# A change to a kernel

A Trainium2 kernel in raw Bass. Each change is traced through the code before it is run; then its result is given, and at the end why.

## The inputs

From the reference program:

~~~python
kernel_name = 'mk_xattn_ffn_d1_seqx_r4_cc21e9'
~~~

The reference program's inputs, by name, type and shape:

~~~text
x: float32 [32, 128, 1024]
ctx_4096: float32 [32, 128, 1024]
L0_xattn_Wq: float32 [128, 128]
L0_xattn_bq: float32 [128]
L0_xattn_Wk: float32 [128, 128]
L0_xattn_bk: float32 [128]
L0_xattn_Wv: float32 [128, 128]
L0_xattn_bv: float32 [128]
L0_xattn_Wo: float32 [128, 128]
L0_xattn_bo: float32 [128]
L0_ffn_gate_w: float32 [8, 1024]
L0_ffn_lora_A: float32 [8, 64, 1024]
L0_ffn_lora_B: float32 [8, 1024, 64]
~~~

## The kernel

This version passes the check below. Parts that the changes do not touch are left out, as marked.

~~~python
from contextlib import ExitStack
import numpy as np
import concourse.bass as bass
from concourse import mybir
F32 = mybir.dt.float32
F32R = mybir.dt.float32r
BF16 = mybir.dt.bfloat16
U32 = mybir.dt.uint32
ALU = mybir.AluOpType
ACT = mybir.ActivationFunctionType
AX_X = mybir.AxisListType.X
P = 128
T = 1024
BATCHES = 32
HEADS = 8
HD = P // HEADS
WINDOW = 16
PAD_LEFT = WINDOW // 2
QT = 16
KT = 32
TILES = T // QT
# ... lines 22 to 27 stand in the diff
PW = P // PAIRS
EXPERTS = 8
RANK = 64
ER = EXPERTS * RANK
FK = T // P
EK = ER // P
HALF = T // 2
ER2 = ER // 2
DW = ER + EXPERTS
D1 = ER2 + EXPERTS
EPS = 1e-5
SCALE = HD ** -0.5
MASKED = -1e30
# ... lines 41 to 43 left out
    def count(self, per, k):
        fixed = per * self.c + k
        return fixed if isinstance(self.j, int) and self.j == 0 else self.j * (2 * per) + fixed
# ... lines 47 to 54 left out
def build(nc, x, ctx, wqkvo, biases, down_w, up_w, ident_in, masks_in, consts_in, out):
    with ExitStack() as stack:
        def sb(name, shape, dt=F32):
            return stack.enter_context(nc.sbuf_tensor(name, shape, dt))
# ... lines 59 to 62 left out
        w_split = sb("w_split", [P, 2, 4 * P], F32R)
        down_split = sb("down_split", [P, 2, FK * DW], F32R)
        up_split = sb("up_split", [P, 2, EK * T], F32R)
        ident = sb("ident", [P, P])
        mask_rows = sb("mask_rows", [P, P], BF16)
        mask_cols = sb("mask_cols", [P, CW], BF16)
# ... lines 69 to 76 stand in the diff
        resid = [resid_pair[:, n * T:(n + 1) * T] for n in range(2)]
# ... lines 78 to 88 stand in the diff
        row_sum = sb("row_sum", [P, TILES])
        row_inv = sb("row_inv", [P, TILES])
        stats = sb("stats", [P, 2, 2, 6])
        moments = sb("moments", [P, 2, 2])
        var_eps = sb("var_eps", [P, 2])
        rstd = sb("rstd", [P, 2])
        shift = sb("shift", [P, 2])
        logits = sb("logits", [P, EXPERTS])
# ... lines 97 to 102 left out
        bank_a = psum("bank_a", T)
        bank_b = [psum(f"bank_b{m}", CW) for m in range(CHUNKS)]
        bank_c = psum("bank_c", T)
        small_in = sem("small_in")
        weights_in = [sem(f"weights_in{n}") for n in range(5)]
        weights_hi, weights_lo = sem("weights_hi"), sem("weights_lo")
        masks_ready, bq_ready = sem("masks_ready"), sem("bq_ready")
        pads_zero = sem("pads_zero")
        q_diag_zero, v_diag_zero = sem("q_diag_zero"), sem("v_diag_zero")
        raw_in = sem("raw_in")
        resid_in = [sem("resid_in0"), sem("resid_in1")]
        stored = [sem("stored0"), sem("stored1")]
        q_placed, v_placed = sem("q_placed"), sem("v_placed")
        q_done, k_done, v_done = sem("q_done"), sem("k_done"), sem("v_done")
        down_done, pv_done, ht_done = sem("down_done"), sem("pv_done"), sem("ht_done")
        scores_done, o_done = sem("scores_done"), sem("o_done")
        up_done, xt_done = sem("up_done"), sem("xt_done")
        q_out, k_out, v_out = sem("q_out"), sem("k_out"), sem("v_out")
        gap_exp, even_out, ht_hi = sem("gap_exp"), sem("even_out"), sem("ht_hi")
        exp_done, xt_hi = sem("exp_done"), sem("xt_hi")
        v_t_done, gate_step, h_done = sem("v_t_done"), sem("gate_step"), sem("h_done")
        attn_done, attn_hi = sem("attn_done"), sem("attn_hi")
        ln1_step, xn_done, xn_hi = sem("ln1_step"), sem("xn_done"), sem("xn_hi")
        ht_lo, max_done, shifted = sem("ht_lo"), sem("max_done"), sem("shifted")
        sum_done, inv_done, prob_t_done = sem("sum_done"), sem("inv_done"), sem("prob_t_done")
        x1_done, ln2_step, xn2_done = sem("x1_done"), sem("ln2_step"), sem("xn2_done")
        ctx_hi, result_done, xt_lo = sem("ctx_hi"), sem("result_done"), sem("xt_lo")
        attn_lo, rstd1, xn_lo = sem("attn_lo"), sem("rstd1"), sem("xn_lo")
        prob_done, rstd2, ctx_lo = sem("prob_done"), sem("rstd2"), sem("ctx_lo")
# ... lines 132 to 147 left out
                    step(*(Batch(j, first + u + d) for d in (1, 0, -1, -2)))
            for i in range(first + 2 * loops, BATCHES + 2):
                step(*(Batch(0, i + d) if 0 <= i + d < BATCHES else None for d in (1, 0, -1, -2)))
        @block.sync
        def _(sp):
# ... lines 153 to 158 stand in the diff
                sp.dma_start(bias[:], biases).then_inc(small_in, 16)
                sp.dma_start(prob[:, 0:P + CW], masks_in).then_inc(small_in, 16)
                sp.dma_start(ident[:], ident_in).then_inc(small_in, 16)
            def step(ahead, cur, prev, old):
                ahead_row, prev_row, old_row = (b and b.row(sp) for b in (ahead, prev, old))
                if ahead:
                    if ahead.c >= 1:
                        sp.wait_ge(ctx_lo, ahead.count(1, 0))
                    sp.dma_start(raw[:], x[ahead_row]).then_inc(raw_in, 16)
                    if ahead.c == 0:
                        constants()
                if prev:
                    if prev.c >= 2:
                        sp.wait_ge(stored[prev.parity], prev.turn(0))
# ... lines 173 to 178 stand in the diff
                    if ahead.c == 0:
                        load_piece(1)
                        load_piece(2)
                        load_piece(3)
                    if ahead.c == 1:
                        sp.wait_ge(weights_lo, 3)
                        load_piece(4)
                if cur:
                    if cur.c >= 1:
# ... lines 188 to 207 stand in the diff
            steps(sp, step)
            sp.wait_ge(stored[0], 16 * (BATCHES // 2))
            sp.wait_ge(stored[1], 16 * (BATCHES // 2))
        @block.tensor
        def _(pe):
            pe.wait_ge(weights_lo, 1)
# ... lines 214 to 219 left out
            def product(*operands):
                for n in range(3):
                    last = one_pass(n, *operands)
                return last
            def project_pass(n, bank, which, source):
# ... lines 225 to 353 stand in the diff
            def split_hi(n):
                _, exact, parts = pieces[n]
                act.wait_ge(weights_in[n], 16)
                nc.scalar.activation(parts[:, 0, :], exact, ACT.Copy).then_inc(weights_hi, 1)
            split_hi(0)
            act.wait_ge(small_in, 16 * 4)
            nc.scalar.activation(mask_rows[:], prob[:, 0:P], ACT.Copy).then_inc(masks_ready, 1)
# ... lines 361 to 428 stand in the diff
        @block.vector
        def _(dve):
            def split_lo(n):
                _, exact, parts = pieces[n]
                dve.wait_ge(weights_hi, n + 1)
                nc.vector.tensor_tensor(parts[:, 1, :], exact, parts[:, 0, :].bitcast(F32),
                                        ALU.subtract).then_inc(weights_lo, 1)
# ... lines 436 to 439 left out
            def layernorm_stats(which, source, semaphore, batch):
# ... lines 441 to 448 left out
                nc.vector.tensor_scalar(var_eps[:, which:which + 1], moments[:, which, 1:2], EPS, None,
                                        ALU.add).then_inc(semaphore, 1)
            def layernorm_shift(which, semaphore, batch):
                nc.vector.scalar_tensor_tensor(shift[:, which:which + 1], moments[:, which, 0:1], -1.0,
                                               rstd[:, which:which + 1], ALU.mult,
                                               ALU.mult).then_inc(semaphore, 1)
# ... lines 455 to 467 stand in the diff
                dve.wait_ge(gate_step, old.count(13, 3))
                fence(gate_step, 2)
                nc.vector.max_index(top_at[:], top[:], logits[:]).then_inc(gate_step, 1)
                dve.wait_ge(gate_step, old.count(13, 5))
                nc.vector.tensor_copy(top_atf[:], top_at[:, 0:2]).then_inc(gate_step, 1)
# ... lines 473 to 486 left out
                nc.vector.tensor_tensor(pick[:, 2, :], pick[:, 0, :], pick[:, 1, :],
                                        ALU.add).then_inc(gate_step, 1)
                dve.wait_ge(gate_step, old.count(13, 13))
            def weigh_experts(old, n):
                experts = slice(n * EXPERTS // 2, (n + 1) * EXPERTS // 2)
                dve.wait_ge(down_done, old.count(2, n + 1))
                if n == 0 and old.c >= 1:
# ... lines 494 to 505 stand in the diff
                if m >= 2 or cur.c >= 1:
                    dve.wait_ge(prob_t_done, cur.count(CHUNKS, m - 1))
                nc.vector.tensor_tensor(prob[:, m % 2 * CW:(m % 2 + 1) * CW].rearrange("p (n j) -> p n j", j=KT), scores,
                                        row_max[:, cols].unsqueeze(2).broadcast_to([P, CT, KT]),
                                        ALU.subtract).then_inc(shifted, 1)
            def weights_sum(cur, m):
                cols = slice(m * CT, (m + 1) * CT)
                dve.wait_ge(exp_done, cur.count(CHUNKS, m + 1))
                nc.vector.tensor_reduce(row_sum[:, cols],
                                        prob[:, m % 2 * CW:(m % 2 + 1) * CW].rearrange("p (n j) -> p n j", j=KT),
                                        AX_X, ALU.add).then_inc(sum_done, 1)
                dve.wait_ge(sum_done, cur.count(CHUNKS, m + 1))
                if m == 0 and cur.c >= 1:
                    dve.wait_ge(prob_done, cur.count(CHUNKS, 0))
# ... lines 520 to 527 stand in the diff
                y = resid[old.parity][:, n * HALF:(n + 1) * HALF]
                dve.wait_ge(up_done, old.count(2, n + 1))
# ... lines 530 to 552 stand in the diff
                    nc.vector.tensor_scalar(raw[:], raw[:], rstd[:, 0:1], shift[:, 0:1], ALU.mult,
# ... lines 554 to 586 stand in the diff
                    for n in range(2):
                        half = slice(n * HALF, (n + 1) * HALF)
                        dve.wait_ge(o_done, prev.count(2, n + 1))
                        nc.vector.scalar_tensor_tensor(x1[:, half], bank_c[:, half], bias[:, 3:4],
                                                       x1[:, half], ALU.add,
                                                       ALU.add).then_inc(x1_done, 1)
# ... lines 593 to 634 stand in the diff
            for padded in (k_sb, v_sb):
                nc.gpsimd.memset(padded[:, 0:PAD_LEFT], 0.0).then_inc(pads_zero, 1)
                nc.gpsimd.memset(padded[:, PAD_LEFT + T:KPAD], 0.0).then_inc(pads_zero, 1)
            nc.gpsimd.memset(q_diag[:], 0.0).then_inc(q_diag_zero, 1)
            pool.wait_ge(small_in, 16 * 4)
            def weights_norm(cur, m):
                cols = slice(m * CT, (m + 1) * CT)
                pool.wait_ge(inv_done, cur.count(CHUNKS, m + 1))
                p3 = prob[:, m % 2 * CW:(m % 2 + 1) * CW].rearrange("p (n j) -> p n j", j=KT)
                nc.gpsimd.tensor_tensor(p3, p3, row_inv[:, cols].unsqueeze(2).broadcast_to([P, CT, KT]),
                                        ALU.mult).then_inc(prob_done, 1)
            def step(ahead, cur, prev, old):
                if ahead:
                    pool.wait_ge(ln1_step, ahead.count(6, 5))
                    nc.gpsimd.tensor_tensor(rstd[:, 0:1], var_eps[:, 0:1], consts[:, 2:3],
                                            ALU.pow).then_inc(rstd1, 1)
# ... lines 651 to 677 stand in the diff
    rows = np.arange(P)
    mask_rows = (rows[:, None] == rows[None, :] % QT).astype(np.float32)
    key = np.arange(CW) % KT
    inside = (key[None, :] >= rows[:, None]) & (key[None, :] < rows[:, None] + WINDOW)
    mask_cols = np.where(inside | (rows[:, None] >= QT), 0.0, MASKED).astype(np.float32)
    consts = np.zeros((P, 4 + EXPERTS), np.float32)
# ... lines 684 to 688 left out
    return np.eye(P, dtype=np.float32), np.concatenate([mask_rows, mask_cols], axis=1), consts
def kernel(**inputs):
# ... lines 691 to 698 left out
    down = a["L0_ffn_lora_A"].reshape(ER, T)
    down = np.concatenate([down[:ER2], a["L0_ffn_gate_w"], down[ER2:]], axis=0)
    down = down.T.reshape(FK, P, DW).transpose(1, 0, 2).reshape(P, FK * DW)
    up = a["L0_ffn_lora_B"].transpose(0, 2, 1).reshape(EK, P, T).transpose(1, 0, 2).reshape(P, EK * T)
    ident, masks, consts = shape_constants()
# ... lines 704 to 715 left out
~~~

## The check

Each version is built for the chip and then run in the instruction-level simulator with its race detector on. The run must end, and the outputs must be finite and agree with the reference within bounds. A version can fail by a data race, a semaphore race, a deadlock, NaN or inf, wrong values, a read of memory that it has not written, or a refusal by the build. The simulator fills memory that was never written with NaN and refuses most reads of bytes that still belong to an earlier tile.

## Change 1, to the kernel above

~~~diff
--- before.py
+++ after.py
@@ -22,6 +22,7 @@
 CHUNKS = 4
 CT = TILES // CHUNKS
 CW = CT * KT
+HT = TILES // 2
 GROUPS = 4
 KPAD = T + 2 * PAD_LEFT
 PAIRS = 4
@@ -69,8 +70,8 @@
         bias = sb("bias", [P, 4])
         bq_scaled = sb("bq_scaled", [P, 1])
         consts = sb("consts", [P, 4 + EXPERTS])
-        q_diag = sb("q_diag", [P, HEADS * T])
-        v_diag = sb("v_diag", [P, PAIRS // 2 * PW * TILES])
+        q_diag = sb("q_diag", [P, HEADS * QT * HT])
+        v_diag = sb("v_diag", [P, PAIRS * PW * HT])
         raw = sb("raw", [P, T])
         src_split = sb("src_split", [P, 2, T], F32R)
         resid_pair = sb("resid_pair", [P, 2 * T])
@@ -78,11 +79,13 @@
         q_sb = sb("q_sb", [P, T])
         k_sb = sb("k_sb", [P, KPAD])
         v_sb = sb("v_sb", [P, KPAD])
-        v_t = sb("v_t", [P, PW * TILES])
+        v_t = sb("v_t", [P, 2, PW * HT])
         prob = sb("prob", [P, 2 * CW])
         prob_t = sb("prob_t", [P, TILES * KT])
         attn = sb("attn", [P, T])
-        mid_split = sb("mid_split", [P, 2, T], F32R)
+        xn2 = sb("xn2", [P, T])
+        attn_split = sb("attn_split", [P, 2, T], F32R)
+        xt_split = sb("xt_split", [P, 2, T], F32R)
         h_sb = sb("h_sb", [P, ER])
         ht_split = sb("ht_split", [P, 2, ER], F32R)
         row_max = sb("row_max", [P, TILES])
@@ -153,6 +156,18 @@
             def load_piece(n):
                 source, buffer, _ = pieces[n]
                 sp.dma_start(buffer, source).then_inc(weights_in[n], 16)
+            def place_q(half):
+                w = QT * HT
+                for h in range(HEADS):
+                    rows = slice(HD * h, HD * (h + 1))
+                    sp.dma_start(q_diag[rows, h * w:(h + 1) * w],
+                                 q_sb[rows, half * w:(half + 1) * w]).then_inc(q_placed, 16)
+            def place_v(half):
+                w = PW * HT
+                for g in range(PAIRS):
+                    rows = slice(PW * g, PW * (g + 1))
+                    sp.dma_start(v_diag[rows, g * w:(g + 1) * w],
+                                 v_t[rows, half, :]).then_inc(v_placed, 16)
             def constants():
                 load_piece(0)
                 sp.dma_start(consts[:], consts_in).then_inc(small_in, 16)
@@ -173,6 +188,9 @@
                     if prev.c <= 1:
                         sp.wait_ge(weights_lo, 5)
                     sp.dma_start(resid[prev.parity], x[prev_row]).then_inc(resid_in[prev.parity], 16)
+                if cur:
+                    sp.wait_ge(scores_done, cur.count(CHUNKS, 2))
+                    place_q(1)
                 if ahead:
                     sp.wait_ge(xn_lo, ahead.count(1, 1))
                     sp.dma_start(raw[:], ctx[ahead_row]).then_inc(raw_in, 16)
@@ -188,20 +206,19 @@
                         sp.wait_ge(pv_done, cur.count(CHUNKS, 0))
                     else:
                         sp.wait_ge(v_diag_zero, 1)
-                    sp.wait_ge(v_t_done, cur.count(1, 1))
-                    for g in range(PAIRS):
-                        at = g % 2 * PW * TILES
-                        sp.dma_start(v_diag[PW * g:PW * (g + 1), at:at + PW * TILES],
-                                     v_t[PW * g:PW * (g + 1), :]).then_inc(v_placed, 16)
+                    sp.wait_ge(v_t_done, cur.count(CHUNKS, 2))
+                    place_v(0)
                 if ahead:
                     if ahead.c >= 1:
                         sp.wait_ge(scores_done, ahead.count(CHUNKS, 0))
                     else:
                         sp.wait_ge(q_diag_zero, 1)
                     sp.wait_ge(q_out, ahead.count(1, 1))
-                    for h in range(HEADS):
-                        sp.dma_start(q_diag[HD * h:HD * (h + 1), h * T:(h + 1) * T],
-                                     q_sb[HD * h:HD * (h + 1), :]).then_inc(q_placed, 16)
+                    place_q(0)
+                if cur:
+                    sp.wait_ge(pv_done, cur.count(CHUNKS, 2))
+                    sp.wait_ge(v_t_done, cur.count(CHUNKS, 4))
+                    place_v(1)
                 if old:
                     sp.wait_ge(result_done, old.count(2, 2))
                     sp.dma_start(out[old_row], resid[old.parity]).then_inc(stored[old.parity], 16)
@@ -225,129 +242,148 @@
                 half = slice(n // 3 * HALF, (n // 3 + 1) * HALF)
                 return one_pass(n % 3, bank[:, half], w_split, slice(which * P, (which + 1) * P),
                                 source, half, True, True)
+            def tiles(m, s):
+                return [(t, m % 2 * CT + t) for t in range(s * CT // GROUPS, (s + 1) * CT // GROUPS)]
+            def open_scores(cur, m):
+                if m >= 2 or cur.c >= 1:
+                    pe.wait_ge(shifted, cur.count(CHUNKS, m - 1))
+                nc.tensor.matmul(bank_b[m % 2][:], mask_rows[:], mask_cols[:],
+                                 start=True, stop=False, skip_group_check=True)
+            def scores_group(m, s):
+                for t, n in tiles(m, s):
+                    at = (m * CT + t) * QT
+                    last = nc.tensor.matmul(bank_b[m % 2][:, t * KT:(t + 1) * KT],
+                                            q_diag[:, n:n + (P - 1) * HT + 1:HT],
+                                            k_sb[:, at:at + KT],
+                                            start=False, stop=t == CT - 1, skip_group_check=True)
+                if s == GROUPS - 1:
+                    last.then_inc(scores_done, 1)
+            def weighted_group(m, s):
+                for t, n in tiles(m, s):
+                    at = (m * CT + t) * KT
+                    last = nc.tensor.matmul(bank_b[2 + m % 2][:, t * PW:(t + 1) * PW],
+                                            v_diag[:, n:n + (P - 1) * HT + 1:HT],
+                                            prob_t[:, at:at + KT], start=True, stop=True)
+                if s == GROUPS - 1:
+                    last.then_inc(pv_done, 1)
+            def transposes(bank, source, blocks):
+                for f in blocks:
+                    last = nc.tensor.transpose(bank[:, f * P:(f + 1) * P],
+                                               source[:, f * P:(f + 1) * P], ident[:])
+                return last
+            def down(n, f):
+                lo, hi = ((0, D1), (D1, DW))[n]
+                last = product(bank_a[:, n * HALF:n * HALF + hi - lo], xt_split,
+                               slice(f * P, (f + 1) * P), down_split,
+                               slice(f * DW + lo, f * DW + hi), f == 0, f == FK - 1)
+                if f == FK - 1:
+                    last.then_inc(down_done, 1)
+            def up(n, e):
+                last = product(bank_a[:, n * HALF:(n + 1) * HALF], ht_split,
+                               slice(e * P, (e + 1) * P), up_split,
+                               slice(e * T + n * HALF, e * T + (n + 1) * HALF),
+                               e == 0, e == EK - 1)
+                if e == EK - 1:
+                    last.then_inc(up_done, 1)
             def step(ahead, cur, prev, old):
-                if cur:
-                    pe.wait_ge(ctx_hi, cur.count(1, 1))
-                    pe.wait_ge(ctx_lo, cur.count(1, 1))
-                    if cur.c >= 2:
-                        pe.wait_ge(x1_done, cur.count(2, -2))
-                    pe.wait_ge(q_out, cur.count(1, 1))
-                    for n in range(6):
-                        last = project_pass(n, bank_c, 2, src_split)
-                    last.then_inc(v_done, 1)
-                    for n in range(6):
-                        if n % 3 == 0 and cur.c >= 3:
-                            pe.wait_ge(result_done, cur.count(2, n // 3 - 5))
-                        last = project_pass(n, bank_a, 1, src_split)
-                    last.then_inc(k_done, 1)
+                if old:
+                    pe.wait_ge(xn2_done, old.count(1, 1))
+                    if old.c >= 1:
+                        pe.wait_ge(result_done, old.count(2, 0))
+                    transposes(bank_a, xn2, range(0, 4)).then_inc(xt_done, 1)
+                    transposes(bank_a, xn2, range(4, FK)).then_inc(xt_done, 1)
+                if cur:
+                    pe.wait_ge(k_out, cur.count(1, 1))
+                    for n in range(3):
+                        project_pass(n, bank_c, 2, src_split)
+                    pe.wait_ge(q_placed, cur.count(32 * HEADS, 16 * HEADS))
+                    for m in range(2):
+                        open_scores(cur, m)
+                        for s in range(GROUPS):
+                            scores_group(m, s)
+                            if m == 0 and s < 3:
+                                last = project_pass(3 + s, bank_c, 2, src_split)
+                                if s == 2:
+                                    last.then_inc(v_done, 1)
+                if prev:
+                    pe.wait_ge(v_placed, prev.count(32 * PAIRS, 32 * PAIRS))
                 if old:
                     pe.wait_ge(xt_hi, old.count(2, 2))
                     pe.wait_ge(xt_lo, old.count(2, 2))
-                    if prev:
-                        pe.wait_ge(shifted, prev.count(CHUNKS, CHUNKS))
-                if prev:
-                    pe.wait_ge(v_placed, prev.count(16 * PAIRS, 16 * PAIRS))
-                for m in range(CHUNKS):
+                    if old.c == 0:
+                        pe.wait_ge(weights_lo, 5)
+                for m in range(2, CHUNKS):
                     if prev:
                         pe.wait_ge(prob_t_done, prev.count(CHUNKS, m + 1))
-                        if m >= 2:
-                            pe.wait_ge(attn_done, prev.count(CHUNKS, m - 1))
-                        elif prev.c >= 1:
-                            pe.wait_ge(xt_lo, prev.count(2, m - 1))
+                        pe.wait_ge(attn_done, prev.count(CHUNKS, m - 1))
                     for s in range(GROUPS):
+                        if prev:
+                            weighted_group(m, s)
                         if old:
-                            if m == s == old.c == 0:
-                                pe.wait_ge(weights_lo, 5)
-                            n, f = divmod(m * GROUPS + s, FK)
-                            lo, hi = ((0, D1), (D1, DW))[n]
-                            last = product(bank_b[2 + n][:, 0:hi - lo], mid_split,
-                                           slice(f * P, (f + 1) * P), down_split,
-                                           slice(f * DW + lo, f * DW + hi), f == 0, f == FK - 1)
-                            if f == FK - 1:
-                                last.then_inc(down_done, 1)
-                        if prev:
-                            for t in range(s * CT // GROUPS, (s + 1) * CT // GROUPS):
-                                n = m * CT + t
-                                for rows in (slice(0, P // 2), slice(P // 2, P)):
-                                    last = nc.tensor.matmul(
-                                        bank_b[m % 2][rows, t * PW:(t + 1) * PW],
-                                        v_diag[rows, n:n + (P // 2 - 1) * TILES + 1:TILES],
-                                        prob_t[rows, n * KT:(n + 1) * KT], start=True, stop=True)
-                            if s == GROUPS - 1:
-                                last.then_inc(pv_done, 1)
-                if ahead:
-                    pe.wait_ge(xn_hi, ahead.count(1, 1))
-                    pe.wait_ge(xn_lo, ahead.count(1, 1))
-                    if cur:
-                        pe.wait_ge(v_out, cur.count(1, 1))
-                if cur:
-                    pe.wait_ge(q_placed, cur.count(16 * HEADS, 16 * HEADS))
-                    pe.wait_ge(k_out, cur.count(1, 1))
-                for m in range(CHUNKS):
-                    if m == 1 and old:
-                        pe.wait_ge(h_done, old.count(2, 2))
-                        if cur:
-                            pe.wait_ge(k_out, cur.count(1, 1))
-                        else:
-                            pe.wait_ge(result_done, old.count(2, 0))
-                        for e in range(EK):
-                            last = nc.tensor.transpose(bank_a[:, e * P:(e + 1) * P],
-                                                       h_sb[:, e * P:(e + 1) * P], ident[:])
-                        last.then_inc(ht_done, 1)
-                    if m == 1 and prev:
-                        pe.wait_ge(attn_hi, prev.count(1, 1))
-                        pe.wait_ge(attn_lo, prev.count(1, 1))
-                    if m == 2 and old:
-                        pe.wait_ge(ht_hi, old.count(1, 1))
-                        pe.wait_ge(ht_lo, old.count(1, 1))
-                    if cur:
-                        if m >= 2 and old:
-                            pe.wait_ge(h_done, old.count(2, m - 1))
-                        if m < 2 and cur.c >= 1:
-                            pe.wait_ge(attn_done, cur.count(CHUNKS, m - 1))
-                        nc.tensor.matmul(bank_b[m][:], mask_rows[:], mask_cols[:],
-                                         start=True, stop=False, skip_group_check=True)
-                    for s in range(GROUPS):
-                        if cur:
-                            for t in range(s * CT // GROUPS, (s + 1) * CT // GROUPS):
-                                n = m * CT + t
-                                last = nc.tensor.matmul(
-                                    bank_b[m][:, t * KT:(t + 1) * KT],
-                                    q_diag[:, n:n + (P - 1) * TILES + 1:TILES],
-                                    k_sb[:, n * QT:n * QT + KT],
-                                    start=False, stop=t == CT - 1, skip_group_check=True)
-                            if s == GROUPS - 1:
-                                last.then_inc(scores_done, 1)
-                        if m == 3 and s == 1 and prev:
-                            pe.wait_ge(xn2_done, prev.count(1, 1))
-                            if cur:
-                                pe.wait_ge(shifted, cur.count(CHUNKS, 2))
-                            for f in range(FK):
-                                last = nc.tensor.transpose(bank_b[f // 4][:, f % 4 * P:(f % 4 + 1) * P],
-                                                           attn[:, f * P:(f + 1) * P], ident[:])
-                                if f % 4 == 3:
-                                    last.then_inc(xt_done, 1)
-                        passes = ((0, 1), (2,), (3, 4), (5,))[s]
-                        if m == 0 and ahead:
-                            for n in passes:
+                            down(0, (m - 2) * GROUPS + s)
+                        if m == 3 and ahead:
+                            if s == 0:
+                                pe.wait_ge(xn_hi, ahead.count(1, 1))
+                                pe.wait_ge(xn_lo, ahead.count(1, 1))
+                                if cur:
+                                    pe.wait_ge(v_out, cur.count(1, 1))
+                            for n in ((0, 1), (2,), (3, 4), (5,))[s]:
                                 last = project_pass(n, bank_c, 0, src_split)
                             if s == GROUPS - 1:
                                 last.then_inc(q_done, 1)
-                        if m == 1 and prev:
-                            if s == 0 and ahead:
-                                pe.wait_ge(q_out, ahead.count(1, 1))
-                            for n in passes:
-                                last = project_pass(n, bank_c, 3, mid_split)
+                if cur:
+                    pe.wait_ge(q_placed, cur.count(32 * HEADS, 32 * HEADS))
+                for m in range(2, CHUNKS):
+                    if cur:
+                        open_scores(cur, m)
+                    for s in range(GROUPS):
+                        if cur:
+                            scores_group(m, s)
+                        if m == 2 and old:
+                            down(1, 2 * s)
+                            down(1, 2 * s + 1)
+                        if m == 3 and prev:
+                            if s == 0:
+                                pe.wait_ge(attn_hi, prev.count(1, 1))
+                                pe.wait_ge(attn_lo, prev.count(1, 1))
+                                if ahead:
+                                    pe.wait_ge(q_out, ahead.count(1, 1))
+                                elif cur:
+                                    pe.wait_ge(v_out, cur.count(1, 1))
+                            for n in ((0, 1), (2,), (3, 4), (5,))[s]:
+                                last = project_pass(n, bank_c, 3, attn_split)
                                 if n % 3 == 2:
                                     last.then_inc(o_done, 1)
-                        if m >= 2 and old:
-                            n, e = m - 2, s
-                            last = product(bank_a[:, n * HALF:(n + 1) * HALF], ht_split,
-                                           slice(e * P, (e + 1) * P), up_split,
-                                           slice(e * T + n * HALF, e * T + (n + 1) * HALF),
-                                           e == 0, e == EK - 1)
-                            if e == EK - 1:
-                                last.then_inc(up_done, 1)
+                        if m == 3 and s == 2 and old:
+                            pe.wait_ge(h_done, old.count(2, 2))
+                            transposes(bank_a, h_sb, range(EK)).then_inc(ht_done, 1)
+                if cur:
+                    pe.wait_ge(v_placed, cur.count(32 * PAIRS, 16 * PAIRS))
+                if old:
+                    pe.wait_ge(ht_hi, old.count(1, 1))
+                    pe.wait_ge(ht_lo, old.count(1, 1))
+                for m in range(2):
+                    if cur:
+                        pe.wait_ge(prob_t_done, cur.count(CHUNKS, m + 1))
+                        if cur.c >= 1:
+                            pe.wait_ge(attn_done, cur.count(CHUNKS, m - 1))
+                    for s in range(GROUPS):
+                        if cur:
+                            weighted_group(m, s)
+                        if old:
+                            up(m, s)
+                        if m == 1 and s < 3 and ahead:
+                            if s == 0:
+                                pe.wait_ge(ctx_hi, ahead.count(1, 1))
+                                pe.wait_ge(ctx_lo, ahead.count(1, 1))
+                                if prev:
+                                    pe.wait_ge(x1_done, prev.count(2, 2))
+                                else:
+                                    pe.wait_ge(q_out, ahead.count(1, 1))
+                            project_pass(2 * s, bank_c, 1, src_split)
+                            last = project_pass(2 * s + 1, bank_c, 1, src_split)
+                            if s == 2:
+                                last.then_inc(k_done, 1)
             steps(pe, step)
         @block.scalar
         def _(act):
@@ -361,68 +397,73 @@
             nc.scalar.activation(mask_cols[:], prob[:, P:P + CW], ACT.Copy).then_inc(masks_ready, 1)
             nc.scalar.activation(bq_scaled[:], bias[:, 0:1], ACT.Copy, scale=SCALE).then_inc(bq_ready, 1)
             act.wait_ge(pads_zero, 4)
-            def even_heads(prev, m):
-                act.wait_ge(pv_done, prev.count(CHUNKS, m + 1))
-                if m == 0 and prev.c >= 1:
-                    act.wait_ge(xt_done, prev.count(2, 0))
-                src = bank_b[m % 2][:].rearrange("p (n h i) -> p n h i", h=2, i=QT)
+            def even_heads(b, m):
+                act.wait_ge(pv_done, b.count(CHUNKS, m + 1))
+                if m == 0 and b.c >= 1:
+                    act.wait_ge(attn_lo, b.count(1, 0))
+                src = bank_b[2 + m % 2][:].rearrange("p (n h i) -> p n h i", h=2, i=QT)
                 dst = attn[:, m * CT * QT:(m + 1) * CT * QT]
                 nc.scalar.activation(dst.rearrange("p (n i) -> p n i", i=QT), src[:, :, 0, :],
                                      ACT.Copy, scale=consts[:, 0:1]).then_inc(even_out, 1)
             def exponentials(cur, m):
                 act.wait_ge(shifted, cur.count(CHUNKS, m + 1))
-                nc.scalar.activation(prob[:, m % 2 * CW:(m % 2 + 1) * CW], prob[:, m % 2 * CW:(m % 2 + 1) * CW], ACT.Exp).then_inc(exp_done, 1)
+                half = slice(m % 2 * CW, (m % 2 + 1) * CW)
+                nc.scalar.activation(prob[:, half], prob[:, half], ACT.Exp).then_inc(exp_done, 1)
             def step(ahead, cur, prev, old):
+                if old:
+                    for n in range(2):
+                        act.wait_ge(xt_done, old.count(2, n + 1))
+                        if n == 0 and old.c >= 1:
+                            act.wait_ge(down_done, old.count(2, 0))
+                        half = slice(n * HALF, (n + 1) * HALF)
+                        nc.scalar.activation(xt_split[:, 0, half], bank_a[:, half],
+                                             ACT.Copy).then_inc(xt_hi, 1)
                 if cur:
                     act.wait_ge(v_done, cur.count(1, 1))
                     if cur.c >= 1:
-                        act.wait_ge(v_t_done, cur.count(1, 0))
+                        act.wait_ge(v_t_done, cur.count(CHUNKS, 0))
                     nc.scalar.activation(v_sb[:, PAD_LEFT:PAD_LEFT + T], bank_c[:], ACT.Identity,
                                          bias=bias[:, 2:3]).then_inc(v_out, 1)
-                    act.wait_ge(k_done, cur.count(1, 1))
-                    if cur.c >= 1:
-                        act.wait_ge(scores_done, cur.count(CHUNKS, 0))
-                    nc.scalar.activation(k_sb[:, PAD_LEFT:PAD_LEFT + T], bank_a[:], ACT.Identity,
-                                         bias=bias[:, 1:2]).then_inc(k_out, 1)
                     if cur.c == 0:
                         split_hi(1)
                         split_hi(2)
                         split_hi(3)
-                if prev:
-                    even_heads(prev, 0)
-                    even_heads(prev, 1)
+                    exponentials(cur, 0)
+                    exponentials(cur, 1)
+                if prev:
+                    even_heads(prev, 2)
+                if ahead:
+                    act.wait_ge(q_done, ahead.count(1, 1))
+                    if ahead.c >= 1:
+                        act.wait_ge(q_placed, ahead.count(32 * HEADS, 0))
+                    else:
+                        act.wait_ge(bq_ready, 1)
+                    nc.scalar.activation(q_sb[:].rearrange("p (h i n) -> p h n i", h=2, n=HT),
+                                         bank_c[:].rearrange("p (h n i) -> p h n i", h=2, i=QT),
+                                         ACT.Identity, bias=bq_scaled[:], scale=SCALE).then_inc(q_out, 1)
+                if prev:
+                    even_heads(prev, 3)
                 if old:
                     act.wait_ge(gate_step, old.count(13, 7))
                     nc.scalar.activation(gate[:, 1:2], gate[:, 0:1], ACT.Exp).then_inc(gap_exp, 1)
-                if prev:
-                    even_heads(prev, 2)
-                    even_heads(prev, 3)
-                if ahead:
-                    act.wait_ge(q_done, ahead.count(1, 1))
-                    if ahead.c >= 1:
-                        act.wait_ge(q_placed, ahead.count(16 * HEADS, 0))
-                    else:
-                        act.wait_ge(bq_ready, 1)
-                    nc.scalar.activation(q_sb[:].rearrange("p (i n) -> p n i", n=TILES),
-                                         bank_c[:].rearrange("p (n i) -> p n i", i=QT), ACT.Identity,
-                                         bias=bq_scaled[:], scale=SCALE).then_inc(q_out, 1)
-                if cur:
-                    exponentials(cur, 0)
+                if cur:
+                    exponentials(cur, 2)
                 if old:
                     act.wait_ge(ht_done, old.count(1, 1))
                     if old.c >= 1:
                         act.wait_ge(up_done, old.count(2, 0))
                     nc.scalar.activation(ht_split[:, 0, :], bank_a[:, 0:ER], ACT.Copy).then_inc(ht_hi, 1)
                 if cur:
-                    exponentials(cur, 1)
-                    exponentials(cur, 2)
-                if prev:
-                    for n in range(2):
-                        act.wait_ge(xt_done, prev.count(2, n + 1))
-                        nc.scalar.activation(mid_split[:, 0, n * HALF:(n + 1) * HALF], bank_b[n][:],
-                                             ACT.Copy).then_inc(xt_hi, 1)
-                if cur:
                     exponentials(cur, 3)
+                    even_heads(cur, 0)
+                if ahead:
+                    act.wait_ge(k_done, ahead.count(1, 1))
+                    if ahead.c >= 1:
+                        act.wait_ge(scores_done, ahead.count(CHUNKS, 0))
+                    nc.scalar.activation(k_sb[:, PAD_LEFT:PAD_LEFT + T], bank_c[:], ACT.Identity,
+                                         bias=bias[:, 1:2]).then_inc(k_out, 1)
+                if cur:
+                    even_heads(cur, 1)
                     if cur.c == 0:
                         split_hi(4)
             steps(act, step)
@@ -455,13 +496,13 @@
                 dve.wait_ge(semaphore, batch.count(6, 6))
             def join_heads(prev, m):
                 dve.wait_ge(even_out, prev.count(CHUNKS, m + 1))
-                src = bank_b[m % 2][:].rearrange("p (n h i) -> p n h i", h=2, i=QT)
+                src = bank_b[2 + m % 2][:].rearrange("p (n h i) -> p n h i", h=2, i=QT)
                 dst = attn[:, m * CT * QT:(m + 1) * CT * QT].rearrange("p (n i) -> p n i", i=QT)
                 nc.vector.scalar_tensor_tensor(dst, src[:, :, 1, :], consts[:, 1:2], dst,
                                                ALU.mult, ALU.add).then_inc(attn_done, 1)
             def choose_experts(old):
                 dve.wait_ge(down_done, old.count(2, 1))
-                nc.vector.tensor_copy(logits[:], bank_b[2][:, ER2:D1]).then_inc(gate_step, 1)
+                nc.vector.tensor_copy(logits[:], bank_a[:, ER2:D1]).then_inc(gate_step, 1)
                 dve.wait_ge(gate_step, old.count(13, 1))
                 fence(gate_step, 2)
                 nc.vector.max(top[:], logits[:]).then_inc(gate_step, 1)
@@ -494,12 +535,12 @@
                     dve.wait_ge(ht_done, old.count(1, 0))
                 nc.vector.tensor_tensor(
                     h_sb[:, n * ER2:(n + 1) * ER2].rearrange("p (e r) -> p e r", r=RANK),
-                    bank_b[2 + n][:, 0:ER2].rearrange("p (e r) -> p e r", r=RANK),
+                    bank_a[:, n * HALF:n * HALF + ER2].rearrange("p (e r) -> p e r", r=RANK),
                     pick[:, 2, experts].unsqueeze(2).broadcast_to([P, EXPERTS // 2, RANK]),
                     ALU.mult).then_inc(h_done, 1)
             def scores_shift(cur, m):
                 cols = slice(m * CT, (m + 1) * CT)
-                scores = bank_b[m][:].rearrange("p (n j) -> p n j", j=KT)
+                scores = bank_b[m % 2][:].rearrange("p (n j) -> p n j", j=KT)
                 dve.wait_ge(scores_done, cur.count(CHUNKS, m + 1))
                 nc.vector.tensor_reduce(row_max[:, cols], scores, AX_X, ALU.max).then_inc(max_done, 1)
                 dve.wait_ge(max_done, cur.count(CHUNKS, m + 1))
@@ -520,8 +561,8 @@
                 nc.vector.reciprocal(row_inv[:, cols], row_sum[:, cols]).then_inc(inv_done, 1)
             def weights_transpose(cur, m):
                 dve.wait_ge(prob_done, cur.count(CHUNKS, m + 1))
-                if m == 0 and cur.c >= 1:
-                    dve.wait_ge(pv_done, cur.count(CHUNKS, 0))
+                if cur.c >= 1:
+                    dve.wait_ge(pv_done, cur.count(CHUNKS, m - 3))
                 nc.vector.transpose(prob_t[:, m * CW:(m + 1) * CW],
                                     prob[:, m % 2 * CW:(m % 2 + 1) * CW]).then_inc(prob_t_done, 1)
             def add_mixture(old, n):
@@ -530,23 +571,18 @@
                 nc.vector.tensor_tensor(y, bank_a[:, n * HALF:(n + 1) * HALF], y,
                                         ALU.add).then_inc(result_done, 1)
             def step(ahead, cur, prev, old):
-                if cur:
-                    dve.wait_ge(v_out, cur.count(1, 1))
-                    if cur.c >= 1:
-                        dve.wait_ge(v_placed, cur.count(16 * PAIRS, 0))
-                    windows = bass.AP(tensor=v_sb[:].tensor, offset=0,
-                                      ap=[[KPAD, P], [QT, TILES], [1, KT]])
-                    nc.vector.transpose(v_t[:].rearrange("p (c n) -> p n c", n=TILES),
-                                        windows).then_inc(v_t_done, 1)
-                    if cur.c == 0:
-                        split_lo(1)
-                        split_lo(2)
-                        split_lo(3)
+                if old:
+                    for n in range(2):
+                        half = slice(n * HALF, (n + 1) * HALF)
+                        dve.wait_ge(xt_hi, old.count(2, n + 1))
+                        nc.vector.tensor_tensor(xt_split[:, 1, half], bank_a[:, half],
+                                                xt_split[:, 0, half].bitcast(F32),
+                                                ALU.subtract).then_inc(xt_lo, 1)
                 if ahead:
                     dve.wait_ge(raw_in, ahead.count(32, 16))
                     layernorm_stats(0, raw, ln1_step, ahead)
-                if prev:
-                    join_heads(prev, 0)
+                if cur:
+                    scores_shift(cur, 0)
                 if ahead:
                     dve.wait_ge(rstd1, ahead.count(1, 1))
                     layernorm_shift(0, ln1_step, ahead)
@@ -554,33 +590,55 @@
                                             ALU.add).then_inc(xn_done, 1)
                     dve.wait_ge(xn_done, ahead.count(1, 1))
                     if cur:
-                        dve.wait_ge(k_done, cur.count(1, 1))
+                        dve.wait_ge(v_done, cur.count(1, 1))
                     nc.vector.tensor_copy(src_split[:, 0, :], raw[:]).then_inc(xn_hi, 1)
-                if prev:
-                    join_heads(prev, 1)
+                if cur:
+                    for h in range(2):
+                        dve.wait_ge(v_out, cur.count(1, 1))
+                        if cur.c >= 1:
+                            dve.wait_ge(v_placed, cur.count(32 * PAIRS, 16 * PAIRS * (h - 1)))
+                        windows = bass.AP(tensor=v_sb[:].tensor, offset=h * HT * QT,
+                                          ap=[[KPAD, P], [QT, HT], [1, KT]])
+                        nc.vector.transpose(v_t[:, h, :].rearrange("p (c n) -> p n c", n=HT),
+                                            windows).then_inc(v_t_done, 2)
+                    if cur.c == 0:
+                        split_lo(1)
+                        split_lo(2)
+                        split_lo(3)
+                    weights_sum(cur, 0)
+                    scores_shift(cur, 1)
+                if prev:
+                    join_heads(prev, 2)
+                if cur:
+                    weights_transpose(cur, 0)
+                    weights_sum(cur, 1)
+                if prev:
+                    join_heads(prev, 3)
+                    dve.wait_ge(attn_done, prev.count(CHUNKS, CHUNKS))
+                    if prev.c >= 1:
+                        dve.wait_ge(o_done, prev.count(2, 0))
+                    nc.vector.tensor_copy(attn_split[:, 0, :], attn[:]).then_inc(attn_hi, 1)
                 if old:
                     choose_experts(old)
                     weigh_experts(old, 0)
-                if prev:
-                    join_heads(prev, 2)
-                    join_heads(prev, 3)
+                if cur:
+                    weights_transpose(cur, 1)
+                if ahead:
+                    dve.wait_ge(raw_in, ahead.count(32, 32))
+                    dve.wait_ge(q_done, ahead.count(1, 1))
+                    nc.vector.tensor_copy(src_split[:, 0, :], raw[:]).then_inc(ctx_hi, 1)
                 if old:
                     weigh_experts(old, 1)
-                if prev:
-                    dve.wait_ge(attn_done, prev.count(CHUNKS, CHUNKS))
-                    if old:
-                        dve.wait_ge(down_done, old.count(2, 2))
-                    nc.vector.tensor_copy(mid_split[:, 0, :], attn[:]).then_inc(attn_hi, 1)
-                if cur:
-                    scores_shift(cur, 0)
+                if cur:
+                    scores_shift(cur, 2)
+                    weights_sum(cur, 2)
                 if old:
                     dve.wait_ge(ht_hi, old.count(1, 1))
                     nc.vector.tensor_tensor(ht_split[:, 1, :], bank_a[:, 0:ER],
                                             ht_split[:, 0, :].bitcast(F32),
                                             ALU.subtract).then_inc(ht_lo, 1)
                 if cur:
-                    weights_sum(cur, 0)
-                    scores_shift(cur, 1)
+                    scores_shift(cur, 3)
                 if prev:
                     x1 = resid[prev.parity]
                     dve.wait_ge(resid_in[prev.parity], prev.turn(1))
@@ -593,42 +651,25 @@
                     dve.wait_ge(x1_done, prev.count(2, 2))
                     layernorm_stats(1, x1, ln2_step, prev)
                 if cur:
-                    weights_transpose(cur, 0)
+                    weights_transpose(cur, 2)
+                    weights_sum(cur, 3)
+                    join_heads(cur, 0)
                 if prev:
                     dve.wait_ge(rstd2, prev.count(1, 1))
                     layernorm_shift(1, ln2_step, prev)
-                    dve.wait_ge(attn_lo, prev.count(1, 1))
-                    nc.vector.tensor_scalar(attn[:], x1[:], rstd[:, 1:2], shift[:, 1:2], ALU.mult,
+                    if prev.c >= 1:
+                        dve.wait_ge(xt_done, prev.count(2, 0))
+                    nc.vector.tensor_scalar(xn2[:], x1[:], rstd[:, 1:2], shift[:, 1:2], ALU.mult,
                                             ALU.add).then_inc(xn2_done, 1)
-                if cur:
-                    weights_sum(cur, 1)
-                if ahead:
-                    dve.wait_ge(raw_in, ahead.count(32, 32))
-                    dve.wait_ge(q_done, ahead.count(1, 1))
-                    nc.vector.tensor_copy(src_split[:, 0, :], raw[:]).then_inc(ctx_hi, 1)
-                if cur:
-                    weights_transpose(cur, 1)
-                    scores_shift(cur, 2)
-                    weights_sum(cur, 2)
-                if prev:
-                    for n in range(2):
-                        half = slice(n * HALF, (n + 1) * HALF)
-                        dve.wait_ge(xt_hi, prev.count(2, n + 1))
-                        nc.vector.tensor_tensor(mid_split[:, 1, half], bank_b[n][:],
-                                                mid_split[:, 0, half].bitcast(F32),
-                                                ALU.subtract).then_inc(xt_lo, 1)
                 if old:
                     add_mixture(old, 0)
                 if cur:
-                    scores_shift(cur, 3)
+                    weights_transpose(cur, 3)
+                    join_heads(cur, 1)
                 if old:
                     add_mixture(old, 1)
-                if cur:
-                    weights_sum(cur, 3)
-                    weights_transpose(cur, 2)
-                    weights_transpose(cur, 3)
-                    if cur.c == 0:
-                        split_lo(4)
+                if cur and cur.c == 0:
+                    split_lo(4)
             steps(dve, step)
         @block.gpsimd
         def _(pool):
@@ -651,27 +692,27 @@
                     pool.wait_ge(xn_hi, ahead.count(1, 1))
                     nc.gpsimd.tensor_tensor(src_split[:, 1, :], raw[:], src_split[:, 0, :].bitcast(F32),
                                             ALU.subtract).then_inc(xn_lo, 1)
+                if cur:
+                    if cur.c == 0:
+                        pool.wait_ge(weights_lo, 4)
+                        nc.gpsimd.memset(v_diag[:], 0.0).then_inc(v_diag_zero, 1)
+                    weights_norm(cur, 0)
+                    weights_norm(cur, 1)
                 if prev:
                     pool.wait_ge(attn_hi, prev.count(1, 1))
-                    nc.gpsimd.tensor_tensor(mid_split[:, 1, :], attn[:], mid_split[:, 0, :].bitcast(F32),
+                    nc.gpsimd.tensor_tensor(attn_split[:, 1, :], attn[:], attn_split[:, 0, :].bitcast(F32),
                                             ALU.subtract).then_inc(attn_lo, 1)
-                if cur:
-                    weights_norm(cur, 0)
+                if ahead:
+                    pool.wait_ge(ctx_hi, ahead.count(1, 1))
+                    nc.gpsimd.tensor_tensor(src_split[:, 1, :], raw[:], src_split[:, 0, :].bitcast(F32),
+                                            ALU.subtract).then_inc(ctx_lo, 1)
+                if cur:
+                    weights_norm(cur, 2)
                 if prev:
                     pool.wait_ge(ln2_step, prev.count(6, 5))
                     nc.gpsimd.tensor_tensor(rstd[:, 1:2], var_eps[:, 1:2], consts[:, 2:3],
                                             ALU.pow).then_inc(rstd2, 1)
                 if cur:
-                    weights_norm(cur, 1)
-                if ahead:
-                    pool.wait_ge(ctx_hi, ahead.count(1, 1))
-                    nc.gpsimd.tensor_tensor(src_split[:, 1, :], raw[:], src_split[:, 0, :].bitcast(F32),
-                                            ALU.subtract).then_inc(ctx_lo, 1)
-                    if ahead.c == 0:
-                        pool.wait_ge(weights_lo, 4)
-                        nc.gpsimd.memset(v_diag[:], 0.0).then_inc(v_diag_zero, 1)
-                if cur:
-                    weights_norm(cur, 2)
                     weights_norm(cur, 3)
             steps(pool, step)
 def shape_constants():
~~~

### Trace

1. Hunks in order.
- `HT = TILES // 2` = 32 is added.
- `q_diag` goes from 8192 to 8*16*32 = 4096 columns. `v_diag` stays at 4096, and `v_t` becomes [P, 2, 1024].
- `mid_split` is replaced by `xn2`, `attn_split` and `xt_split`.
- SP gains `place_q(half)` and `place_v(half)`. q_placed now gains 256 per batch and v_placed 128.
- PE is reordered: k for `ahead` runs in the preceding step; scores use bank_b[0..1], PV bank_b[2..3], and down, xt, ht and up use bank_a; q, k, v and o use bank_c.
- ACT, DVE and Pool are reordered to match. v_t_done gains 2 per transpose.

2. Space and shapes. q_diag loses 16 KiB per partition, xn2 adds 4 KiB and xt_split 8 KiB, a net fall. `n:n+(P-1)*HT+1:HT` with n=31 ends at 31+127*32 = 4095, inside 4096. The windows AP for h=1 ends at 512+31*16+31 = 1039, inside KPAD 1040. PSUM tensors stay as they were: 2+4+2 banks.

3. Layout. ACT writes q_sb as (half, i, n) and `place_q` copies 512 columns into head block h, so q_diag column = (h*16+i)*32+n, which the stride HT picks. The tile is `m % 2 * CT + t` and the keys start at `(m*CT+t)*QT`, so m=2,3 need half 1. `v_t[:, h, :]` holds (c n); block g gives column (g*32+c)*32+n. PV now contracts all 128 rows into 128 output rows; off-diagonal rows are zero from the two memsets. The result is what two 64-row products gave.

4. Is q_diag rewritten under its readers? `place_q(1)` waits `scores_done, cur.count(CHUNKS, 2)`, and PE takes m=2 only after `q_placed, cur.count(32*HEADS, 32*HEADS)`. The next `place_q(0)` waits for all four scores. For c=0 PE's first wait is 128, and only half 0 can have been issued, since half 1 depends on scores that need that wait. So no count mixes two halves. q_sb is rewritten after `q_placed, ahead.count(32*HEADS, 0)`: 256 for batch 1, meaning both halves landed.

5. v_diag and v_t. `place_v(0)` waits pv_done 4c, `place_v(1)` waits 4c+2. PE waits v_placed 128c+64 for m=0,1 and 128c+128 for m=2,3 in the next step. DVE's transposes wait 128c-64 and 128c; the former is half 0 of batch c-1. v_t_done reaches 4c+2 and 4c+4, the values SP waits for, and ACT waits 4c before overwriting v_sb. The Trainium skill's overview says compute semaphores step by 1. Can `then_inc(v_t_done, 2)` be refused? The printed lines show no builder check on the amount, and the counts themselves agree; some doubt stays.

6. Scores banks. `open_scores` waits shifted 4c+m-1. m=0 in batch 1 needs 3, which is batch 0's m=2, the last user of bank_b[0]; m=2 needs 4c+1. Each bank has one `start=True` opener and then `start=False` tiles, so no other opener clears its bits.

7. PV banks. m=2 waits attn_done 4c+1 (bank_b[2] joined for m=0), m=3 4c+2; m=0 of batch c waits 4c-1, batch c-1's m=2. prob_t chunk m is overwritten after pv_done 4c+m-3, that chunk's reader in batch c-1. ACT reads first; DVE's join waits even_out, so those two never meet in one bank.

8. bank_a. xt waits `result_done, old.count(2, 0)`; down waits xt_hi and xt_lo 2; weigh_experts waits down_done; ht waits h_done 2; up waits ht_hi and ht_lo; add_mixture waits up_done. Halves sit in separate 2 KiB banks: down(0) uses 0:264, down(1) 512:768. While DVE reads logits, PE writes only the second bank.

9. bank_c. v waits k_out; q waits v_out; o waits q_out; k waits x1_done, or q_out without `prev`. In step 32 there is neither `ahead` nor `cur`, so o of batch 31 has no explicit wait on x1 of batch 30. Is it loose? `attn_hi` of batch 31 comes from DVE after `layernorm_stats(1, ...)`, which stands behind `dve.wait_ge(x1_done, prev.count(2, 2))`. PE waits attn_hi, so the order is carried. Step 31 takes the `elif cur` wait on v_out.

10. Split buffers. xn_hi waits v_done cur; ctx_hi waits q_done; xn_lo and ctx_lo follow their hi parts. attn_split waits o_done, xt_split down_done, xn2 xt_done. `even_heads(b, 0)` waits `attn_lo, b.count(1, 0)`, so attn is not overwritten before batch c-1's split is complete.

11. Deadlock, step -1: ahead=0 only. x, xn, q, q_out, ctx, k (no prev, q_out wait), k_out, `place_q(0)`. Step 0: v and scores 0; DVE `scores_shift(cur, 0)`; xn_hi after v_done; v_t; split_lo 1..3 after ACT's split_hi, releasing Pool's `weights_lo, 4` memset before weights_norm(0). SP passes `place_q(1)`, the ctx load and weights_lo 3, then `place_v(0)`.

12. Deadlock, a middle step. DVE shift 1 precedes ACT's exp 1 and even(prev,2); PV prev 2,3 run after scores 1; q_done leads to q_out, even(prev,3), join 3, choose_experts, gap_exp. ctx_hi needs SP's ctx load, which stands behind `place_q(1)` only. h_done 2 needs down(1), interleaved with scores 2, ahead of the ht wait in m=3. exp 3 precedes even(cur,0); join 0 follows; k_done needs ctx_lo and x1_done, both issued before DVE waits for join 1. Pool's attn_lo sits after weights_norm 1, whose inverse DVE writes before attn_hi. No cycle appears. In the last step old=31 needs only xn2, already made.

13. Start-up weights. The `pieces` table is left out. Its printed waits (weights_lo 3, 4 and 5) survive, and down still waits 5 at old.c == 0. attn is first written earlier, in step 0; whether anything staged there cannot be read from the printed lines.

14. Weighing. Every renewed buffer has a wait naming its last reader. The riskiest new access is `place_q(1)` over half 0, closed by `sp.wait_ge(scores_done, cur.count(CHUNKS, 2))`. Remaining doubts are the increment of 2 and the unseen staging table. The forecast is a pass.

Verdict before the run: it passes the check (chance of passing: 83 in 100).

### Result

The version passed the check.

## Why change 1 passed

A near version deadlocked:

~~~text
DeadlockException: Deadlock detected!
simulate(): machine quiescent with 20 timeline(s) still parked — deadlock:
  core 0 I-2101: parked on SemWait { wait: SyncWait { sync_type: semaphore, id: 148, ant_name: Some("shifted"), wait_mode: sem_ge_imm, wait_value: Some(2), wait_reg: None }, receive_overhead_ns: 8 }
  core 0 I-2406: parked on SemWait { wait: SyncWait { sync_type: semaphore, id: 159, ant_name: Some("rstd1"), wait_mode: sem_ge_imm, wait_value: Some(2), wait_reg: None }, receive_overhead_ns: 7 }
[cut]
~~~

From that version to this one (the hunks that bear on the fault; 4 others are left out):

~~~diff
--- before.py
+++ after.py
@@ -694,4 +694,7 @@
                                             ALU.subtract).then_inc(xn_lo, 1)
                 if cur:
+                    if cur.c == 0:
+                        pool.wait_ge(weights_lo, 4)
+                        nc.gpsimd.memset(v_diag[:], 0.0).then_inc(v_diag_zero, 1)
                     weights_norm(cur, 0)
                     weights_norm(cur, 1)
@@ -704,7 +707,4 @@
                     nc.gpsimd.tensor_tensor(src_split[:, 1, :], raw[:], src_split[:, 0, :].bitcast(F32),
                                             ALU.subtract).then_inc(ctx_lo, 1)
-                    if ahead.c == 0:
-                        pool.wait_ge(weights_lo, 4)
-                        nc.gpsimd.memset(v_diag[:], 0.0).then_inc(v_diag_zero, 1)
                 if cur:
                     weights_norm(cur, 2)
~~~

The place most easily broken is start-up, where Pool clears `v_diag` behind `pool.wait_ge(weights_lo, 4)`. The fourth increment is DVE's `split_lo(3)`. After the reordering it stands in the step with cur 0, behind `dve.wait_ge(rstd1, ahead.count(1, 1))`, which for batch 1 is rstd1 2. Pool makes that value at the head of its own step with ahead 1.

In the near version Pool waited for weights_lo 4 under `if ahead.c == 0:`, one step earlier. Pool could not reach its second rstd1 increment, DVE could not reach `split_lo(1)`, and the two waited on each other. The message shows rstd1 parked at 2. The wait for shifted 2 is likely ACT's `exponentials(cur, 1)`, since `scores_shift(cur, 1)` lies behind DVE's blocked wait.

Here the memset stands under `if cur.c == 0:`, after Pool's rstd1 and xn_lo for batch 1, so DVE is released first. The kernel before the change could keep the earlier place because DVE ran its three `split_lo` calls ahead of the rstd1 wait. The rule, from the code and each engine's program order: a wait must not stand ahead of an increment that its own producer needs.

On a chip. No chip run of this version is shown, and a pass in the simulator leaves that open.

The trace in hindsight. The forecast was right. Step 11 decides: it sets the memset after `split_lo` and ACT's `split_hi`, but leaves out the rstd1 2 that DVE needs first, so the cycle is only partly closed.

Step 12, "behind `place_q(1)` only": false. SP also waits `xn_lo, ahead.count(1, 1)`, and the residual load's waits stand earlier on that queue. Also "needs only xn2": PE waits result_done 62 too, and `add_mixture` reads `resid`.

Step 14, "Every renewed buffer has a wait naming its last reader": false for bank_c in the step with prev 31, ordered through attn_hi, as step 9 found.

The result settles step 5's doubt over the increment of 2, and step 13's staging doubt for the checker. Step 13 rested on left-out lines.

To carry over. When engine queues are reordered, follow each start-up-only wait back to its producer and check that nothing ahead of that producer on its queue needs an increment standing behind the wait.
